# A change to a kernel

A Trainium2 kernel in raw Bass. Each change is traced through the code before it is run; then its result is given, and at the end why.

## The inputs

From the reference program:

~~~python
kernel_name = 'mk_adj_ffn_d2_adj_256_6cd0a5'
~~~

The reference program's inputs, by name, type and shape:

~~~text
x: float32 [4096, 256]
adj: float32 [4096, 4096]
L0_gnn_W: float32 [256, 256]
L0_gnn_B: float32 [256]
L0_ffn_W_in: float32 [256, 1160]
L0_ffn_conv_w: float32 [640, 4]
L0_ffn_conv_b: float32 [640]
L0_ffn_dt_bias: float32 [8]
L0_ffn_A_log: float32 [8]
L0_ffn_D: float32 [8]
L0_ffn_norm_w: float32 [512]
L0_ffn_W_out: float32 [512, 256]
L0_ffn_W_lin: float32 [256, 256]
L0_ffn_b_lin: float32 [256]
L1_gnn_gcn_w: float32 [256, 256]
L1_gnn_gcn_b: float32 [256]
L1_gnn_ln_g: float32 [256]
L1_gnn_ln_b: float32 [256]
L1_gnn_w_in: float32 [256, 1024]
L1_gnn_conv_w: float32 [512, 4]
L1_gnn_conv_b: float32 [512]
L1_gnn_w_xp: float32 [512, 48]
L1_gnn_w_dt: float32 [16, 512]
L1_gnn_b_dt: float32 [512]
L1_gnn_A_log: float32 [512, 16]
L1_gnn_D_skip: float32 [512]
L1_gnn_w_out: float32 [512, 256]
L1_ffn_Wr: float32 [256, 8]
L1_ffn_br: float32 [8]
L1_ffn_W1: float32 [8, 256, 512]
L1_ffn_b1: float32 [8, 512]
L1_ffn_W2: float32 [8, 512, 256]
L1_ffn_b2: float32 [8, 256]
L1_ffn_gamma: float32 [256]
L1_ffn_beta: float32 [256]
~~~

## The kernel

This version passes the check below. Parts that the changes do not touch are left out, as marked.

~~~python
import numpy as np
import concourse.bass as bass
from concourse import mybir
from contextlib import ExitStack
F32 = mybir.dt.float32
U32 = mybir.dt.uint32
ALU = mybir.AluOpType
ACT = mybir.ActivationFunctionType
AX = mybir.AxisListType
N, D, TB = 4096, 256, 512
NB = N // TB
NJ = N // 128
# ... lines 13 to 19 left out
for _name, _n in (("cw0", 24), ("cb0", 6), ("cw1", 16), ("cb1", 4), ("D0", 4), ("nw", 4), ("blin", 2), ("gcnb", 2),
                  ("lng", 2), ("lnb", 2), ("bdt", 4), ("A1", 64), ("D1", 4), ("gamma", 2), ("beta", 2)):
    COLS[_name] = (_at, _n)
    _at += _n
NCOL = _at
HALVED = COLS["D0"][0]
NROW = 256 + 32 + 8
class Line:
    def __init__(self, sem):
        self.sem, self.count, self.ops = sem, 0, []
    def __call__(self, fn, *after, signal=True):
        self.ops.append((list(after), fn, self.sem if signal else None, 1))
        self.count += signal
        return (self.sem, self.count) if signal else None
    def dma(self, lane, out, in_, *after, **kw):
        lane.count += 16
        self.ops.append((list(after), lambda e: e.dma_start(out, in_, **kw), lane.sem, 16))
        return (lane.sem, lane.count)
    def play(self, engine):
        seen = {}
        for after, fn, sem, step in self.ops:
            for s, value in flat(after):
                if seen.get(id(s), 0) < value:
                    seen[id(s)] = value
                    engine.wait_ge(s, value)
# ... lines 45 to 50 stand in the diff
def flat(after):
    for a in after:
        if a is None:
            continue
        if isinstance(a, list):
            yield from flat(a)
        else:
            yield a
class Slot:
    def __init__(self, buf):
        self.buf, self.free = buf, []
class Ring:
    def __init__(self, bufs):
        self.slots, self.at = [Slot(b) for b in bufs], 0
    def take(self):
        s = self.slots[self.at % len(self.slots)]
        self.at += 1
        assert s.free is not None, "the slot has no reader yet"
        over, s.free = s.free, None
        return s, over
def build(nc, t):
    with ExitStack() as ctx:
        def sem(name):
            return ctx.enter_context(nc.semaphore(name))
        def sb(c, name, shape, dt=F32):
            return c.enter_context(nc.sbuf_tensor(name, shape, dt))
        PE, DVE, SCA, POOL, SP = (Line(sem(n)) for n in ("s_pe", "s_dve", "s_act", "s_pool", "s_sp"))
        lanes = {}
        def lane(name):
            if name not in lanes:
                lanes[name] = Lane(sem("d_" + name))
            return lanes[name]
        def mm(out, lhsT, rhs, start, stop, *after, signal=False, skip=False):
            return PE(lambda e: e.matmul(out, lhsT, rhs, start=start, stop=stop, skip_group_check=skip),
                      *after, signal=signal)
        def tr(out, in_, ident, *after, signal=False):
            return PE(lambda e: e.transpose(out, in_, ident), *after, signal=signal)
        table = [None]
        def act(out, in_, func, *after, scale=1.0, bias=0.0, accum=None):
            need = {ACT.Ln: LNEXP, ACT.Exp: LNEXP, ACT.Tanh: TANH, ACT.Gelu: GELU}.get(func)
            if need is not None and table[0] != need:
                table[0] = need
                SCA(lambda e: e.preload_act_table_set(need), signal=False)
            if accum is None:
                return SCA(lambda e: e.activation(out, in_, func, bias=bias, scale=scale), *after)
            return SCA(lambda e: e.activation(out, in_, func, bias=bias, scale=scale, accum_out=accum), *after)
        def tt(line, out, a, b, op, *after):
            return line(lambda e: e.tensor_tensor(out, a, b, op), *after)
        def ts(line, out, a, s1, s2, op0, op1, *after):
            if op1 is None:
                return line(lambda e: e.tensor_scalar(out, a, s1, None, op0), *after)
            return line(lambda e: e.tensor_scalar(out, a, s1, s2, op0, op1), *after)
        def stt(out, a, s, b, op0, op1, *after):
            return DVE(lambda e: e.scalar_tensor_tensor(out, a, s, b, op0, op1), *after)
        def barrier():
            now = [(l.sem, l.count) for l in (PE, DVE, SCA, POOL) if l.count]
            now += [(l.sem, l.count) for l in lanes.values() if not l.sem in raw_sems]
            return now
        P = [ctx.enter_context(nc.psum_tensor(f"ps{i}", [128, 512], F32)) for i in range(8)]
        consts = sb(ctx, "consts", [128, 5, 128])
# ... lines 111 to 117 stand in the diff
        c_tok = SP.dma(lane("consts"), consts[:, :, :], t["consts"])
        k_tok = SP.dma(lane("cols"), cols[:, :], t["cols"])
        k_tok = ts(DVE, cols[:, 0:HALVED], cols[:, 0:HALVED], 0.5, None, ALU.mult, None, k_tok)
        NCH = NB * NJ // 2
        raw_tok = {}
        raw_lanes = [lane(f"raw{i}") for i in range(4)]
        raw_sems = [l.sem for l in raw_lanes]
        def load_raw(g, *after):
            if g >= 2 * NCH:
                return
            ib, q = divmod(g % NCH, NJ // 2)
            raw_tok[g] = SP.dma(raw_lanes[g % 4], raw[g % 4][:, :, :], t["adjT"][ib, :, 2 * q:2 * q + 2, :], *after)
        for g in range(4):
            load_raw(g)
        def layer_norm(take, x, xc, sq, r, x_tok, free):
            m, over = take()
            for k in range(2):
                tok = mm(m.buf[:, :], avg, x[:, k, :], k == 0, k == 1, over, x_tok, c_tok, signal=k == 1)
            sub = tt(DVE, xc[:, :, :], x[:, :, :], m.buf[:, None, :].broadcast_to([128, 2, TB]), ALU.subtract, tok, free)
            m.free = [sub]
            yield
            s = act(sq[:, :, :], xc[:, :, :], ACT.Square, sub, free)
            v, over = take()
            for k in range(2):
                tok = mm(v.buf[:, :], avg, sq[:, k, :], k == 0, k == 1, over, s, signal=k == 1)
            yield
            l = act(r[:, :], v.buf[:, :], ACT.Ln, tok, free, bias=EPS)
            v.free = [l]
            l = act(r[:, :], r[:, :], ACT.Exp, l, scale=-0.5)
            yield
            done[0] = tt(DVE, xc[:, :, :], xc[:, :, :], r[:, None, :].broadcast_to([128, 2, TB]), ALU.mult, l)
        done = [None]
        def run(gen):
# ... lines 151 to 157 stand in the diff
        Wc = sb(cA, "Wc", [128, 4, D])
# ... lines 159 to 173 stand in the diff
        rdA = sb(cA, "rdA", [128, 8, 128])
        E = [sb(cA, f"E{i}", [128, 8, 128]) for i in range(2)]
        xdt = [sb(cA, f"xdt{i}", [128, 512]) for i in range(2)]
        xdec = sb(cA, "xdec", [128, 512])
        bn = sb(cA, "bn", [128, 64])
        cbm = sb(cA, "cbm", [128, 128])
        tmp = sb(cA, "tmp", [128, 512])
        Y2 = sb(cA, "Y2", [128, 4, 512])
        YT = sb(cA, "YT", [128, 4, TB])
        h0 = sb(cA, "hs0", [64, 512])
        hd = sb(cA, "hd", [64, 512])
        w0_tok = SP.dma(lane("W0"), W0[:, :, :], t["W0"])
        rows_tok = SP.dma(lane("rows"), rows[:, :], t["rows"].broadcast_to([128, NROW]))
# ... lines 187 to 189 left out
        ring = Ring(P[2:8])
        take = ring.take
# ... lines 192 to 197 left out
        for m in range(4):
            b, over = take()
            for k in range(2):
                tok = mm(b.buf[:, 0:256], woutT[:, k, m * 128:(m + 1) * 128], YT[:, k, 0:256], k == 0, k == 1,
                         over, wout_tok, wlin_tok, signal=k == 1)
# ... lines 203 to 218 left out
        P_free = [[], []]
        P_tok = [None, None]
        msg1_tok = {}
        def product_a(ib):
            if ib == 0:
                prep_a(0)
                prep_a(1)
            for q in range(NJ // 2):
                g = ib * (NJ // 2) + q
                prep_a(g + 2)
# ... lines 229 to 235 stand in the diff
                            P_tok[d] = tok
                    if l == 0:
                        yield
                w_free[g] = tok
                yield
        x_free = []
        def messages_0(ib, xb, xc, sq, rr, ln):
            x_tok = SP.dma(lane("x" + ln), xb[:, :, :], t["xT"][:, :, ib * TB:(ib + 1) * TB], bufs.get(ln))
            yield from layer_norm(take, xb, xc, sq, rr, x_tok, bufs.get(ln))
            xn = done[0]
            yield
            last = []
            for s in range(4):
                b, over = take()
# ... lines 250 to 256 stand in the diff
            bufs[ln] = last
        bufs = {}
        p = product_a(0)
        second = (cc[:, 0:2, :], cc[:, 2:4, :], cc[:, 4:6, :], th[:, 0, :])
        for pair in range(NB // 2):
            one_, two = messages_0(2 * pair, xb, xc, sq, rr, "a"), messages_0(2 * pair + 1, *second, "b")
            next(one_)
            live = [one_, two]
            while live:
                for gen in list(live):
                    if next(gen, "end") == "end":
                        live.remove(gen)
            for _ in range(8):
                next(p, None)
        run(p)
# ... lines 272 to 286 stand in the diff
            for s in range(4):
                for k in range(2):
# ... lines 289 to 295 stand in the diff
            a = act(av, av, ACT.Ln, a, bias=1.0)
            dt_tok = stt(dt, v, 0.0, av, ALU.max, ALU.add, a)
            dA_tok = tt(DVE, dA.rearrange("p (c h) -> p c h", c=4), dt.rearrange("p (c h) -> p c h", c=4),
                        Abc[:, None, :].broadcast_to([128, 4, 8]), ALU.mult, dt_tok, a_tok)
            yield
            cv = []
            for m in range(6):
                w = 128 if m < 4 else 64
                c0 = 512 + 128 * m if m < 4 else 1024 + 64 * (m - 4)
                b, over = take()
                for k in range(2):
                    tok = mm(b.buf[0:w, :], Win[:, k, c0:c0 + w], xc[:, k, :], k == 0, k == 1, over, signal=k == 1)
                a = act(xbc[0:w, m, 3:TB + 3], b.buf[0:w, :], ACT.Identity, tok, halo_tok)
# ... lines 309 to 315 stand in the diff
                yield
            halo_tok = [POOL(lambda e: e.tensor_copy(xbc[:, 0:4, 0:3], xbc[:, 0:4, TB:TB + 3]), cv),
                        POOL(lambda e: e.tensor_copy(xbc[0:64, 4:6, 0:3], xbc[0:64, 4:6, TB:TB + 3]), cv)]
            for s in range(4):
                b, over = take()
# ... lines 321 to 328 stand in the diff
            tf = free["th"]
            for what, w in ((cc[:, 0:2, :], 128), (cc[:, 2:4, :], 128), (cc[0:64, 4:6, :], 64),
                            (z[:, 0:2, :], 128), (z[:, 2:4, :], 128)):
                a = act(th[0:w, :, :], what, ACT.Tanh, cv, zt, tf)
# ... lines 333 to 348 stand in the diff
                Es, xd = E[s % 2], xdt[s % 2]
                rd = tt(POOL, rdA[:, :, :], tri[:, None, :].broadcast_to([128, 8, 128]),
                        dA[:, 8 * s:8 * s + 8, None].broadcast_to([128, 8, 128]), ALU.mult, dA_tok, rd_free)
                seg = []
                for i in range(2):
                    b, over = take()
                    rd_free = mm(b.buf[:, :], trig, rdA[:, 4 * i:4 * i + 4, :].rearrange("p h l -> p (h l)"), True, True,
                                 over, rd, signal=True)
                    a = act(Es[:, 4 * i:4 * i + 4, :].rearrange("p h l -> p (h l)"), b.buf[:, :], ACT.Exp, rd_free,
                            free.get(("E", s % 2)))
# ... lines 359 to 384 left out
                off = mm(Yo.buf[:, :], cc[0:64, 5, ts_], h0[:, :], True, True, over, h_tok, signal=True)
                Y, over = take()
                for m in range(4):
                    mm(Y.buf[:, m * 128:(m + 1) * 128], cc[:, m, ts_], diagD[:, m, :], m == 0, False, over, dd_tok,
                       skip=True)
                for h in range(8):
                    dia = mm(Y.buf[:, h * 64:(h + 1) * 64], Es[:, h, :], xd[:, h * 64:(h + 1) * 64], False, h == 7,
                             M_tok, xd_tok, signal=h == 7, skip=True)
                free[("E", s % 2)] = dia
                S, over = take()
                st = mm(S.buf[0:64, :], bn[:, :], xdec[:, :], True, True, over, bn_tok, xdec_tok, signal=True)
# ... lines 396 to 402 stand in the diff
                a = tt(DVE, tmp[:, :], tmp[:, :], Y.buf[:, :], ALU.add, a, dia)
# ... lines 404 to 416 stand in the diff
                y3 = ts(DVE, Y2[:, s, :], Y2[:, s, :], rms[:, s:s + 1], None, ALU.mult, None, rms_tok)
                b, over = take()
                for m in range(4):
                    tok = tr(b.buf[:, m * 128:(m + 1) * 128], Y2[:, s, m * 128:(m + 1) * 128], ident, over, y3,
                             signal=m == 3)
                yt = act(YT[:, :, s * 128:(s + 1) * 128], b.buf[:, :].rearrange("p (m l) -> p m l", m=4), ACT.Identity,
                         tok, free.get("YT"))
# ... lines 424 to 426 left out
            free["Y2"] = tok
            for m in range(2):
                b, over = take()
                for k in range(4):
                    tok = mm(b.buf[:, :], Wc[:, k, m * 128:(m + 1) * 128], YT[:, k, :], k == 0, k == 3, over, yt, wc_tok,
                             signal=k == 3)
                x2 = stt(xb[:, m, :], b.buf[:, :], col("blin", m), xb[:, m, :], ALU.add, ALU.add, tok)
                b.free = [x2]
# ... lines 435 to 452 stand in the diff
        raw_free = {}
        def product_b(ib):
            for q in range(NJ // 2):
                g = NCH + ib * (NJ // 2) + q
# ... lines 457 to 463 stand in the diff
                            P_tok[d] = tok
                    if l == 0:
# ... lines 466 to 487 stand in the diff
        w1 = sb(cB, "w1", [128, 2, 1024])
        wxp = sb(cB, "wxp", [128, 4, 48])
        wdt = sb(cB, "wdt", [16, 512])
        wo1 = sb(cB, "wo1", [128, 4, D])
        sums = sb(cB, "sums", [128, 2, NB])
        u = [sb(cB, f"u{i}", [128, 4, TB]) for i in range(2)]
# ... lines 494 to 504 stand in the diff
        x3 = sb(cB, "x3", [128, 2, TB])
# ... lines 506 to 517 stand in the diff
        wo1_tok = SP.dma(lane("wo1"), wo1[:, :, :], t["wo1"], over_a)
        w_tok1 = ts(DVE, w1[:, :, 512:1024], w1[:, :, 512:1024], 0.5, None, ALU.mult, None, w_tok1, over_a)
        A1 = cols[:, COLS["A1"][0]:COLS["A1"][0] + 64]
        a = act(A1, A1, ACT.Exp, k_tok)
        A1_tok = ts(DVE, A1, A1, -1.0, None, ALU.mult, None, a)
        halo1 = [POOL(lambda e: e.memset(xcb[:, :, 0:3], 0.0), over_a)]
        hst_tok = [POOL(lambda e: e.memset(hst[:, :, :], 0.0), over_a)]
# ... lines 525 to 538 stand in the diff
                xn = ts(DVE, hb[:, k, :], hb[:, k, :], col("lng", k), col("lnb", k), ALU.mult, ALU.add, a)
            yield
            cv = []
            for m in range(4):
                b, over = takeb()
                for k in range(2):
                    tok = mm(b.buf[:, :], w1[:, k, m * 128:(m + 1) * 128], hb[:, k, :], k == 0, k == 1, over, xn, w_tok1,
                             signal=k == 1)
                a = act(xcb[:, m, 3:TB + 3], b.buf[:, :], ACT.Identity, tok, halo1)
# ... lines 548 to 558 left out
            for m in range(4):
                b, over = takeb()
                for k in range(2):
                    tok = mm(b.buf[:, :], w1[:, k, 512 + m * 128:640 + m * 128], hb[:, k, :], k == 0, k == 1, over,
                             signal=k == 1)
                zt = act(sz[p][:, m, :], b.buf[:, :], ACT.Identity, tok, fb.get(("sz", p)))
# ... lines 565 to 568 left out
            for i in range(4):
                what = (u[p], sz[p])[i // 2][:, 2 * (i % 2):2 * (i % 2) + 2, :]
                a = act(th1[:, :, :], what, ACT.Tanh, cv, zt, tf)
                a = stt(what, th1[:, :, :], 1.0, what, ALU.add, ALU.mult, a)
                tf = [a]
                if i == 1:
                    u_tok[ib] = a
                if i == 3:
                    sz_tok[ib] = a
            yield
            b, over = takeb()
            for k in range(4):
                tok = mm(b.buf[0:48, :], wxp[:, k, :], u[p][:, k, :], k == 0, k == 3, over, u_tok[ib], wxp_tok,
# ... lines 582 to 589 stand in the diff
                         signal=True)
                v = ts(DVE, dtt[p][:, m, :], b.buf[:, :], col("bdt", m), None, ALU.add, None, tok, fb.get(("dt", p)))
                b.free = [v]
                if m % 2 == 0:
                    yield
                    continue
                what = dtt[p][:, m - 1:m + 1, :]
                a = act(th1[:, :, :], what, ACT.Abs, v, tf)
                a = act(th1[:, :, :], th1[:, :, :], ACT.Exp, a, scale=-1.0)
                a = act(th1[:, :, :], th1[:, :, :], ACT.Ln, a, bias=1.0)
                yield
                dt1_tok[ib] = stt(what, what, 0.0, th1[:, :, :], ALU.max, ALU.add, a)
                tf = [dt1_tok[ib]]
# ... lines 603 to 667 stand in the diff
        out_toks = []
        x3_free = [over_a]
        xs_tok, xn3_tok = {}, {}
        sum_toks = []
        def post_b(ib):
            nonlocal x3_free
            p = ib % 2
            blk = slice(ib * TB, (ib + 1) * TB)
            x_tok = SP.dma(lane("x3"), x3[:, :, :], t["x2"][:, :, blk], x2_tok[ib], x3_free)
            for m in range(2):
                b, over = takeb()
                for k in range(4):
                    tok = mm(b.buf[:, :], wo1[:, k, m * 128:(m + 1) * 128], u[p][:, k, :], k == 0, k == 3, over,
                             gate_tok[ib], wo1_tok, signal=k == 3)
                x_tok = tt(DVE, x3[:, m, :], x3[:, m, :], b.buf[:, :], ALU.add, tok, x_tok)
                b.free = [x_tok]
                yield
            fb[("u", p)] = [tok]
            xs_tok[ib] = SP.dma(lane(f"x3s{ib}"), t["x3"][:, :, blk], x3[:, :, :], x_tok)
            yield from layer_norm(takeb, x3, x3, sq1, r1, [x_tok], [xs_tok[ib]])
            xn = done[0]
            sum_toks.append(DVE(lambda e: e.tensor_reduce(sums[:, :, ib], x3[:, :, :], AX.X, ALU.add), xn))
            xn3_tok[ib] = SP.dma(lane(f"xn3{ib}"), t["xn3"][:, :, blk], x3[:, :, :], xn)
            x3_free = [xn3_tok[ib], sum_toks[-1]]
            yield
# ... lines 693 to 714 stand in the diff
        cC = ExitStack()
        mean = sb(cC, "mean", [128, 2])
        Wr = sb(cC, "Wr", [128, 2, 8])
        br = sb(cC, "br", [1, 8])
        q = sb(cC, "q", [1, 16, 8])
# ... lines 720 to 722 left out
        W2 = sb(cC, "W2", [128, 2, 4, D])
# ... lines 724 to 726 left out
        xn = [sb(cC, f"xn{i}", [128, 2, TB]) for i in range(3)]
# ... lines 728 to 744 left out
        for ib in range(3):
            load_c(ib)
        a = DVE(lambda e: e.tensor_reduce(mean[:, :], sums[:, :, :], AX.X, ALU.add), over_b, sum_toks)
        b, over = takec()
# ... lines 749 to 759 left out
        b.free = [a]
# ... lines 761 to 773 left out
        b, over = takec()
        tok = mm(b.buf[:, 0:2], one[0:1, :], row[11][:, 0:2], True, True, over, a, signal=True)
        tw_tok = DVE(lambda e: e.tensor_copy(tw[:, :], b.buf[:, 0:2]), tok)
        b.free = [tw_tok]
        e_tok = []
        for k in range(2):
# ... lines 780 to 786 left out
            SP.ops.append(([idx_tok], first, ln.sem, 16))
            e_tok.append((ln.sem, ln.count))
            for name, dst, pat in (("b1", b1[:, k, :], "o p m -> p (o m)"), ("W2", W2[:, k, :, :], "o p k f -> p (o k) f"),
# ... lines 790 to 792 left out
                SP.ops.append(([], lambda e, name=name, dst=dst, pat=pat, got=got: e.dma_start(
                    dst, t[name][bass.ds(got["v"], 1)].rearrange(pat)), ln.sem, 16))
                e_tok.append((ln.sem, ln.count))
# ... lines 796 to 833 left out
        for ib in range(NB):
# ... lines 835 to 845 left out
        def _(e):
# ... lines 847 to 849 left out
            for ln in lanes.values():
                e.wait_ge(ln.sem, ln.count)
# ... lines 852 to 863 left out
def kernel(**inputs):
# ... lines 865 to 880 left out
    parts = {
# ... lines 882 to 891 left out
    arrays = {
        "xT": tiles(a["x"].T),
# ... lines 894 to 898 left out
        "Wlin": tiles(a["L0_ffn_W_lin"]), "Wg": tiles(a["L1_gnn_gcn_w"]), "w1": tiles(a["L1_gnn_w_in"]),
# ... lines 900 to 902 left out
        "W2": a["L1_ffn_W2"].reshape(8, 4, 128, 256).transpose(0, 2, 1, 3),
        "b1": a["L1_ffn_b1"].reshape(8, 4, 128).transpose(0, 2, 1),
        "b2": a["L1_ffn_b2"].reshape(8, 2, 128).transpose(0, 2, 1),
    }
    arrays = {"in_" + k: np.ascontiguousarray(v) for k, v in arrays.items()}
# ... lines 908 to 914 stand in the diff
    r = run_bass_kernel_spmd(nc, [arrays], core_ids=[0])
    got = r.results[0]["out_0"]
    return np.ascontiguousarray(got.transpose(2, 1, 0).reshape(N, D))
~~~

## The check

Each version is built for the chip and then run in the instruction-level simulator with its race detector on. The run must end, and the outputs must be finite and agree with the reference within bounds. A version can fail by a data race, a semaphore race, a deadlock, NaN or inf, wrong values, a read of memory that it has not written, or a refusal by the build. The simulator fills memory that was never written with NaN and refuses most reads of bytes that still belong to an earlier tile. The race detector takes semaphore waits and drains, with what follows from them, as order. Queue order serves between TensorE's matmuls and transposes, except in the row-tile case below; on another engine it does not order a compute instruction's write after an earlier compute instruction's read, whatever the distance. It also counts as data races, when nothing orders them, two engines on one PSUM bank and 32-partition quadrant, reads included; two matmuls from different row tiles of one tiling mode into one bank and quadrant; and two Pool instructions in which different Q7 cores both read or both write the same 16 partitions, the cores being counted from each operand's start partition. A wait on an engine's compute instruction covers its earlier compute instructions. Most reads of SBUF or PSUM bytes last written under another tensor's name are refused, padding included.

## Change 1, to the kernel above

~~~diff
--- before.py
+++ after.py
@@ -45,6 +45,18 @@
             ins = fn(engine)
             if sem is not None:
                 ins.then_inc(sem, step)
+def weave(*parts):
+    live = [[0, n, g] for g, n in parts]
+    while live:
+        part = min(live, key=lambda p: (p[0] + 1) / p[1])
+        part[0] += 1
+        if next(part[2], "end") == "end":
+            live.remove(part)
+def steps(gen, n):
+    for _ in range(n):
+        if next(gen, "end") == "end":
+            return
+        yield
 class Lane:
     def __init__(self, sem):
         self.sem, self.count = sem, 0
@@ -111,7 +123,7 @@
         ident, tri, trig, avg, one = (consts[:, i, :] for i in range(5))
         cols = sb(ctx, "cols", [128, NCOL])
         raw = [sb(ctx, f"raw{i}", [128, 2, TB]) for i in range(4)]
-        msg2 = sb(ctx, "msg2", [128, NJ, D])
+        msg = sb(ctx, "msg", [128, NJ, D])
         def col(name, i=0, n=1):
             a = COLS[name][0] + i
             return cols[:, a:a + n]
@@ -151,7 +163,6 @@
             for _ in gen:
                 pass
         cA = ExitStack()
-        msg1 = sb(cA, "msg1", [128, NJ, D])
         wgt = [sb(cA, f"wgt{i}", [128, 2, TB]) for i in range(3)]
         W0 = sb(cA, "W0", [128, 2, D])
         Win = sb(cA, "Win", [128, 2, 1160])
@@ -159,15 +170,18 @@
         rows = sb(cA, "rows", [128, NROW])
         Bbc, dtb, Abc = rows[:, 0:256], rows[:, 256:288], rows[:, 288:296]
         diagD = sb(cA, "diagD", [128, 4, 128])
-        xb = sb(cA, "xb", [128, 2, TB])
+        xbs = [sb(cA, f"xb{i}", [128, 2, TB]) for i in range(2)]
+        xb = xbs[0]
         xc = sb(cA, "xc", [128, 2, TB])
         sq = sb(cA, "sq", [128, 2, TB])
         rr = sb(cA, "rr", [128, TB])
         xbc = sb(cA, "xbc", [128, 6, TB + 3])
-        cc = sb(cA, "cc", [128, 6, TB])
+        ccs = [sb(cA, f"cc{i}", [128, 6, TB]) for i in range(2)]
+        cc = ccs[0]
         th = sb(cA, "th", [128, 2, TB])
-        z = sb(cA, "z", [128, 4, TB])
-        sm = sb(cA, "sm", [128, 8, 32])
+        zs = [sb(cA, f"z{i}", [128, 4, TB]) for i in range(2)]
+        sms = [sb(cA, f"sm{i}", [128, 4, 32]) for i in range(2)]
+        mst = sb(cA, "mst", [128, 4, D])
         ecd = sb(cA, "ecd", [128, 3, 4, 8])
         ms = sb(cA, "ms", [128, 4])
         rms = sb(cA, "rms", [128, 4])
@@ -229,7 +243,7 @@
                 for l in range(2):
                     j = 2 * q + l
                     for d in range(2):
-                        tok = mm(P[d][:, :], msg1[:, j, d * 128:(d + 1) * 128], wgt[g % 3][:, l, :], j == 0, j == NJ - 1,
+                        tok = mm(P[d][:, :], msg[:, j, d * 128:(d + 1) * 128], wgt[g % 3][:, l, :], j == 0, j == NJ - 1,
                                  w_tok[g], msg1_tok[j], P_free[d] if j == 0 else None,
                                  signal=(l == 1 and d == 1) or j == NJ - 1)
                         if j == NJ - 1:
@@ -250,7 +264,7 @@
                 for k in range(2):
                     tok = mm(b.buf[:, 0:256], xc[:, k, s * 128:(s + 1) * 128], W0[:, k, :], k == 0, k == 1,
                              over, xn, w0_tok, signal=k == 1)
-                msg1_tok[4 * ib + s] = tt(DVE, msg1[:, 4 * ib + s, :], b.buf[:, 0:256], Bbc, ALU.add, tok, rows_tok)
+                msg1_tok[4 * ib + s] = tt(DVE, msg[:, 4 * ib + s, :], b.buf[:, 0:256], Bbc, ALU.add, tok, rows_tok)
                 b.free = [msg1_tok[4 * ib + s]]
                 last = [tok]
                 yield
@@ -272,15 +286,20 @@
         h_tok, h_read = zero_tok, []
         x2_tok, msg2_tok = {}, {}
         halo_tok = zero_tok
-        free = {"xb": bufs["a"], "xc": bufs["a"], "cc": bufs["b"], "th": bufs["b"]}
-        def mamba_a(ib):
-            nonlocal h_tok, h_read, halo_tok
-            x_tok = SP.dma(lane("xa"), xb[:, :, :], t["xT"][:, :, ib * TB:(ib + 1) * TB], free["xb"])
+        free = {("xb", 0): bufs["a"], "xc": bufs["a"], ("cc", 0): bufs["b"], "th": bufs["b"]}
+        x1_tok, pre_tok = {}, {}
+        def evac_a(ib):
+            p = ib % 2
+            a = SP.dma(lane(f"xb{p}"), xbs[p][:, :, :], t["xT"][:, :, ib * TB:(ib + 1) * TB], free.get(("xb", p)))
             for k in range(2):
-                x_tok = tt(DVE, xb[:, k, :], xb[:, k, :], P[k][:, :], ALU.add, x_tok, P_tok[k])
-                P_free[k] = [x_tok]
-            yield
-            yield from layer_norm(take, xb, xc, sq, rr, x_tok, free["xc"])
+                a = tt(DVE, xbs[p][:, k, :], xbs[p][:, k, :], P[k][:, :], ALU.add, a, P_tok[k])
+                P_free[k] = [a]
+            x1_tok[ib] = a
+        def pre_a(ib):
+            nonlocal halo_tok
+            p = ib % 2
+            xb, cc, z, sm = xbs[p], ccs[p], zs[p], sms[p]
+            yield from layer_norm(take, xb, xc, sq, rr, x1_tok[ib], free["xc"])
             xn = done[0]
             yield
             b, over = take()
@@ -289,7 +308,7 @@
                     tok = mm(b.buf[:, 8 * s:8 * s + 8], xc[:, k, s * 128:(s + 1) * 128], Win[:, k, 1152:1160],
                              k == 0, k == 1, over, xn, win_tok, signal=k == 1)
             v, av, dt, dA = sm[:, 0, :], sm[:, 1, :], sm[:, 2, :], sm[:, 3, :]
-            a = tt(DVE, v, b.buf[:, 0:32], dtb, ALU.add, tok, rows_tok, free.get("sm"))
+            a = tt(DVE, v, b.buf[:, 0:32], dtb, ALU.add, tok, rows_tok, free.get(("sm", p)))
             b.free = [a]
             a = act(av, v, ACT.Abs, a)
             a = act(av, av, ACT.Exp, a, scale=-1.0)
@@ -309,7 +328,7 @@
                 b.free = [a]
                 c = cc[0:w, m, :]
                 a = ts(DVE, c, xbc[0:w, m, 0:TB], col("cw0", 4 * m)[0:w, :], col("cb0", m)[0:w, :],
-                       ALU.mult, ALU.add, a, k_tok, free["cc"])
+                       ALU.mult, ALU.add, a, k_tok, free.get(("cc", p)))
                 for k in range(1, 4):
                     a = stt(c, xbc[0:w, m, k:k + TB], col("cw0", 4 * m + k)[0:w, :], c, ALU.mult, ALU.add, a)
                 cv.append(a)
@@ -321,8 +340,10 @@
                 for k in range(2):
                     tok = mm(b.buf[:, :], xc[:, k, s * 128:(s + 1) * 128], Win[:, k, 0:512], k == 0, k == 1, over,
                              signal=k == 1)
-                zt = act(z[:, s, :], b.buf[:, :], ACT.Identity, tok, free.get("z"))
+                zt = act(z[:, s, :], b.buf[:, :], ACT.Identity, tok, free.get(("z", p)))
                 b.free = [zt]
+                if s == 1:
+                    yield
             free["xc"] = [tok]
             yield
             sil, ztok = [], []
@@ -333,16 +354,24 @@
                 a = stt(what, th[0:w, :, :], 1.0, what, ALU.add, ALU.mult, a)
                 tf = [a]
                 sil.append(a)
+                if what is not z[:, 2:4, :] and len(sil) in (2, 3):
+                    yield
             free["th"] = tf
-            sil_tok = sil[2]
-            z_tok = sil[4]
-            yield
+            pre_tok[ib] = (sil[2], sil[4], dt_tok, dA_tok)
+            yield
+        def ssd_a(ib):
+            nonlocal h_tok, h_read
+            p = ib % 2
+            xb, cc, z, sm = xbs[p], ccs[p], zs[p], sms[p]
+            dt, dA = sm[:, 2, :], sm[:, 3, :]
+            sil_tok, z_tok, dt_tok, dA_tok = pre_tok[ib]
             b, over = take()
             for i, w in enumerate((tri, trig, one)):
                 tok = mm(b.buf[:, 32 * i:32 * i + 32], w, dA, True, True, over, dA_tok, signal=i == 2)
             ecd_tok = act(ecd[:, :, :, :].rearrange("p a c h -> p (a c h)"), b.buf[:, 0:96], ACT.Exp, tok, free.get("ecd"))
             b.free = [ecd_tok]
             ms_tok = []
+            tmp_free = free.get("tmp")
             rd_free = free.get("rdA")
             for s in range(4):
                 ts_ = slice(s * 128, (s + 1) * 128)
@@ -396,7 +425,7 @@
                 free["xdec"], free["bn"] = st, st
                 free[("xdt", s % 2)] = [dia, xdec_tok]
                 a = tt(DVE, tmp[:, :].rearrange("p (h q) -> p h q", h=8), Yo.buf[:, :].rearrange("p (h q) -> p h q", h=8),
-                       ecd[:, 0, s, :, None].broadcast_to([128, 8, 64]), ALU.mult, off, ecd_tok)
+                       ecd[:, 0, s, :, None].broadcast_to([128, 8, 64]), ALU.mult, off, ecd_tok, tmp_free)
                 Yo.free = [a]
                 h_tok = tt(DVE, h0[:, :], hd[:, :], S.buf[0:64, :], ALU.add, st, hd_tok, off)
                 S.free = [h_tok]
@@ -404,13 +433,12 @@
                 Y.free = [a]
                 a = tt(DVE, Y2[:, s, :], tmp[:, :], z[:, s, :], ALU.mult, a, z_tok, free.get("Y2"), wc_tok)
                 a = act(tmp[:, :], Y2[:, s, :], ACT.Square, a, accum=ms[:, s:s + 1])
-                free_tmp = a
+                tmp_free = [a]
                 ms_tok.append(a)
-                DVE(lambda e: e.memset(sm[:, 7, 0:1], 0.0), free_tmp)
-                yield
-            free["cc"], free["z"], free["rdA"] = [dia, off], [a], rd_free
+                yield
+            free[("cc", p)], free[("z", p)], free["rdA"] = [dia, off], [a], rd_free
             free["ecd"] = [st, h_tok, a, xdec_tok]
-            free["sm"] = [rd_free, h_tok]
+            free[("sm", p)] = [rd_free, h_tok]
             a = act(rms[:, :], ms[:, :], ACT.Ln, ms_tok, scale=1.0 / 512, bias=EPS)
             rms_tok = act(rms[:, :], rms[:, :], ACT.Exp, a, scale=-0.5)
             for s in range(4):
@@ -435,18 +463,27 @@
                 yield
             free["YT"] = tok
             x2_tok[ib] = SP.dma(lane(f"x2_{ib}"), t["x2"][:, :, ib * TB:(ib + 1) * TB], xb[:, :, :], x2)
-            yield from layer_norm(take, xb, xc, sq, rr, x2, free["xc"])
+            yield
+            yield from layer_norm(take, xb, Y2[:, 0:2, :], Y2[:, 2:4, :], tmp, x2, [free["Y2"], tmp_free])
             xn = done[0]
-            free["xb"] = [xn, x2_tok[ib]]
-            yield
+            free[("xb", p)] = [xn, x2_tok[ib]]
+            free["tmp"] = [xn]
+            yield
+            a = None
             for s in range(4):
                 b, over = take()
                 for k in range(2):
-                    tok = mm(b.buf[:, 0:256], xc[:, k, s * 128:(s + 1) * 128], Wg[:, k, :], k == 0, k == 1,
+                    tok = mm(b.buf[:, 0:256], Y2[:, k, s * 128:(s + 1) * 128], Wg[:, k, :], k == 0, k == 1,
                              over, xn, wg_tok, signal=k == 1)
-                msg2_tok[4 * ib + s] = act(msg2[:, 4 * ib + s, :], b.buf[:, 0:256], ACT.Identity, tok)
-                b.free = [msg2_tok[4 * ib + s]]
-            free["xc"] = [tok]
+                if ib < NB - 2:
+                    a = act(mst[:, s, :], b.buf[:, 0:256], ACT.Identity, tok, free.get("mst"))
+                else:
+                    a = msg2_tok[4 * ib + s] = act(msg[:, 4 * ib + s, :], b.buf[:, 0:256], ACT.Identity, tok, last_a[0])
+                b.free = [a]
+            free["Y2"] = [tok]
+            if ib < NB - 2:
+                m2_tok[ib] = SP.dma(lane(f"m2_{ib}"), t["m2"][:, 4 * ib:4 * ib + 4, :], mst[:, :, :], a)
+                free["mst"] = [m2_tok[ib]]
             yield
         Wg = W0
         wg_tok = SP.dma(lane("W0"), W0[:, :, :], t["Wg"], bufs["a"], bufs["b"])
@@ -457,7 +494,7 @@
                 for l in range(2):
                     j = 2 * q + l
                     for d in range(2):
-                        tok = mm(P[d][:, :], msg2[:, j, d * 128:(d + 1) * 128], raw[g % 4][:, l, :], j == 0, j == NJ - 1,
+                        tok = mm(P[d][:, :], msg[:, j, d * 128:(d + 1) * 128], raw[g % 4][:, l, :], j == 0, j == NJ - 1,
                                  raw_tok[g], msg2_tok[j], P_free[d] if j == 0 else None,
                                  signal=(l == 1 and d == 1) or j == NJ - 1)
                         if j == NJ - 1:
@@ -466,22 +503,30 @@
                         yield
                 load_raw(g + 4, tok)
                 yield
-        STEPS_A = 34
+        m2_tok, last_a = {}, [None]
+        evac_a(0)
+        p1 = product_a(1)
+        weave((pre_a(0), 14), (p1, 32))
         for ib in range(NB):
-            side = product_a(ib + 1) if ib + 1 < NB else product_b(0)
-            limit = 32 if ib + 1 < NB else 28
-            gone = 0
-            for i, _ in enumerate(mamba_a(ib)):
-                want = min(limit, (i + 1) * limit // STEPS_A)
-                while gone < want:
-                    next(side)
-                    gone += 1
-            while gone < limit:
-                next(side)
-                gone += 1
+            parts = [(ssd_a(ib), 22)]
             if ib + 1 < NB:
-                run(side)
-        run(side)
+                evac_a(ib + 1)
+                parts.append((pre_a(ib + 1), 15))
+            if ib + 2 < NB:
+                parts.append((product_a(ib + 2), 32))
+            elif ib + 2 == NB:
+                last_a[0] = list(P_tok)
+                for b in range(NB - 2):
+                    tok = SP.dma(lane(f"m2_{b}"), msg[:, 4 * b:4 * b + 4, :], t["m2"][:, 4 * b:4 * b + 4, :],
+                                 m2_tok[b], P_tok)
+                    for s in range(4):
+                        msg2_tok[4 * b + s] = tok
+                pb = product_b(0)
+                parts.append((steps(pb, 12), 12))
+            else:
+                parts.append((steps(pb, 16), 16))
+            weave(*parts)
+        run(pb)
         over_a = barrier()
         cA.close()
         cB = ExitStack()
@@ -494,11 +539,12 @@
         sz = [sb(cB, f"sz{i}", [128, 4, TB]) for i in range(2)]
         dtt = [sb(cB, f"dt{i}", [128, 4, TB]) for i in range(2)]
         du = sb(cB, "du", [128, 4, TB])
-        bcr = [sb(cB, f"bc{i}", [128, 2, 2, TB]) for i in range(3)]
-        dAr = Ring([sb(cB, f"dA{i}", [128, 2, TB]) for i in range(2)])
-        dBr = Ring([sb(cB, f"dB{i}", [128, 2, TB]) for i in range(2)])
-        hr = Ring([sb(cB, f"h{i}", [128, 2, TB]) for i in range(2)])
-        hst = sb(cB, "hst", [128, 4, 16])
+        bcr = [sb(cB, f"bc{i}", [128, 4, TB]) for i in range(2)]
+        dBr = Ring([sb(cB, f"dB{i}", [128, TB]) for i in range(4)])
+        hr = Ring([sb(cB, f"h{i}", [128, 4, TB]) for i in range(3)])
+        acc = sb(cB, "acc", [128, 4, TB])
+        Ct = [sb(cB, f"Ct{i}", [128, 4, 48]) for i in range(2)]
+        hst = sb(cB, "hst", [128, 16, 4])
         xcb = sb(cB, "xcb", [128, 4, TB + 3])
         hb = sb(cB, "hb", [128, 2, TB])
         sq1 = sb(cB, "sq1", [128, 2, TB])
@@ -506,12 +552,10 @@
         r1 = sb(cB, "r1", [128, TB])
         th1 = sb(cB, "th1", [128, 2, TB])
         dbc = sb(cB, "dbc", [48, TB])
-        ring_b = Ring(P[2:4])
-        for s, o in zip(ring_b.slots, ring.slots[0:2]):
+        ring_b, dAr, hTr = Ring(P[2:4]), Ring(P[4:6]), Ring(P[6:8])
+        for s, o in zip(ring_b.slots + dAr.slots + hTr.slots, ring.slots):
             s.free = o.free
         takeb = ring_b.take
-        yb = P[4:8]
-        y_free = [o.free for o in ring.slots[2:6]]
         w_tok1 = SP.dma(lane("w1"), w1[:, :, :], t["w1"], over_a)
         wxp_tok = SP.dma(lane("wxp"), wxp[:, :, :], t["wxp"], over_a)
         wdt_tok = SP.dma(lane("wdt"), wdt[:, :], t["wdt"], over_a)
@@ -525,14 +569,16 @@
         SCA(lambda e: e.activation(th1[:, 0, 0:1], cols[:, 0:1], ACT.Identity), over_a)
         fb = {}
         u_tok, sz_tok, dt1_tok, bcs_tok = {}, {}, {}, {}
-        h_prev = {(m, n): hst_tok for m in range(4) for n in range(8)}
+        h_prev = {n: hst_tok for n in range(16)}
+        hb_tok = {}
+        def evac_b(ib):
+            for k in range(2):
+                hb_tok[ib] = act(hb[:, k, :], P[k][:, :], ACT.Relu, P_tok[k], fb.get("hb"), k_tok, bias=col("gcnb", k))
+                P_free[k] = [hb_tok[ib]]
         def pre_b(ib):
             nonlocal halo1
             p = ib % 2
-            for k in range(2):
-                hbt = act(hb[:, k, :], P[k][:, :], ACT.Relu, P_tok[k], fb.get("hb"), k_tok, bias=col("gcnb", k))
-                P_free[k] = [hbt]
-            yield
+            hbt = hb_tok[ib]
             yield from layer_norm(takeb, hb, hb, sq1, r1, hbt, None)
             a = done[0]
             for k in range(2):
@@ -582,8 +628,15 @@
                          signal=k == 3)
             db = act(dbc[:, :], b.buf[0:48, :], ACT.Identity, tok, fb.get("dbc"))
             b.free = [db]
-            bcs_tok[ib] = SP.dma(lane("bcs"), t["bc"][ib], dbc[16:48, :], db)
-            yield
+            bcs_tok[ib] = SP.dma(lane("bcs"), t["bc"][ib], dbc[16:32, :], db)
+            yield
+            b, over = takeb()
+            for s in range(4):
+                tok = tr(b.buf[:, 48 * s:48 * s + 48], dbc[:, s * 128:(s + 1) * 128], ident[0:48, 0:48], over, db,
+                         signal=s == 3)
+            ct_tok[ib] = act(Ct[p][:, :, :].rearrange("p a n -> p (a n)"), b.buf[:, 0:192], ACT.Identity, tok,
+                             fb.get(("Ct", p)))
+            b.free = [ct_tok[ib]]
             for m in range(4):
                 b, over = takeb()
                 tok = mm(b.buf[:, :], wdt[:, m * 128:(m + 1) * 128], dbc[0:16, :], True, True, over, db, wdt_tok,
@@ -603,65 +656,85 @@
                 yield
             fb["dbc"] = [tok, bcs_tok[ib]]
             fb["th"] = tf
-        bc_tok, bc_free = {}, {}
+        bc_tok, bc_free, ct_tok = {}, {}, {}
         def load_bc(i):
-            ib, n = divmod(i, 8)
-            if ib >= NB:
-                return
-            src = t["bc"][ib].rearrange("(w n) s -> w n s", w=2)[:, 2 * n:2 * n + 2, :]
-            toks = []
-            for w in range(2):
-                toks.append(SP.dma(lane(f"bc{w}{i % 3}"), bcr[i % 3][:, w, :, :],
-                                   src[w:w + 1, :, :].broadcast_to([128, 2, TB]), bcs_tok[ib], bc_free.get(i - 3)))
-            bc_tok[i] = toks
+            ib, n = divmod(i, 4)
+            if ib < NB:
+                src = t["bc"][ib][4 * n:4 * n + 4, :].rearrange("(o n) s -> o n s", o=1)
+                bc_tok[i] = SP.dma(lane(f"bc{i % 2}"), bcr[i % 2][:, :, :], src.broadcast_to([128, 4, TB]), bcs_tok[ib],
+                                   bc_free.get(i - 2))
         def scan_b(ib):
             p = ib % 2
-            for k in range(3 if ib == 0 else 0):
-                load_bc(k)
-            if ib:
-                for k in range(3):
-                    load_bc(8 * ib + k)
+            load_bc(4 * ib)
+            load_bc(4 * ib + 1)
             du_tok = {}
             for m in range(4):
-                du_tok[m] = tt(DVE, du[:, m, :], dtt[p][:, m, :], u[p][:, m, :], ALU.mult, dt1_tok[ib], u_tok[ib],
+                du_tok[m] = tt(POOL, du[:, m, :], dtt[p][:, m, :], u[p][:, m, :], ALU.mult, dt1_tok[ib], u_tok[ib],
                                fb.get("du"))
-            for n in range(8):
-                i = 8 * ib + n
-                bc = bcr[i % 3]
+            held = {}
+            acc_tok = fb.get("acc")
+            def gather(n):
+                nonlocal acc_tok
+                hh, h_toks = held.pop(n)
+                new = []
+                for s in range(4):
+                    b, over = hTr.take()
+                    for m in range(4):
+                        tok = tr(b.buf[:, m * 128:(m + 1) * 128], hh.buf[:, m, s * 128:(s + 1) * 128], ident, over,
+                                 h_toks[m], signal=m == 3)
+                    c = Ct[p][:, s, 32 + n:33 + n]
+                    if n == 0:
+                        a = ts(DVE, acc[:, s, :], b.buf[:, :], c, None, ALU.mult, None, tok, ct_tok[ib], acc_tok)
+                    else:
+                        a = stt(acc[:, s, :], b.buf[:, :], c, acc[:, s, :], ALU.mult, ALU.add, tok, acc_tok[s])
+                    b.free = [a]
+                    new.append(a)
+                    yield
+                acc_tok = new
+                hh.free = [tok, h_prev[n]]
+            for n in range(17):
+                if n < 16:
+                    i = 4 * ib + n // 4
+                    hh, over_h = hr.take()
+                    toks = []
+                g = gather(n - 1) if n else iter(())
                 for m in range(4):
-                    dB, over = dBr.take()
-                    db_tok = tt(POOL, dB.buf[:, :, :], du[:, m, None, :].broadcast_to([128, 2, TB]), bc[:, 0, :, :],
-                                ALU.mult, du_tok[m], bc_tok[i], over)
-                    dA_, over = dAr.take()
-                    for j in range(2):
-                        q = 16 * m + 2 * n + j
-                        da_tok = act(dA_.buf[:, j, :], dtt[p][:, m, :], ACT.Exp, dt1_tok[ib], A1_tok, over,
+                    if n < 16:
+                        dB, over = dBr.take()
+                        db_tok = tt(POOL, dB.buf[:, :], du[:, m, :], bcr[i % 2][:, n % 4, :], ALU.mult, du_tok[m],
+                                    bc_tok[i], over)
+                        dA_, over = dAr.take()
+                        q = 16 * m + n
+                        da_tok = act(dA_.buf[:, :], dtt[p][:, m, :], ACT.Exp, dt1_tok[ib], A1_tok, over,
                                      scale=A1[:, q:q + 1])
-                    hh, over = hr.take()
-                    for j in range(2):
-                        s_tok = DVE(lambda e, hh=hh, dA_=dA_, dB=dB, j=j, m=m, n=n: e.tensor_tensor_scan(
-                            hh.buf[:, j, :], dA_.buf[:, j, :], dB.buf[:, j, :], hst[:, m, 2 * n + j:2 * n + j + 1],
-                            ALU.mult, ALU.add), da_tok, db_tok, h_prev[m, n], over)
-                    dB.free, dA_.free = [s_tok], [s_tok]
-                    h_prev[m, n] = [DVE(lambda e, hh=hh, m=m, n=n: e.tensor_copy(
-                        hst[:, m, 2 * n:2 * n + 2], hh.buf[:, :, TB - 1]), s_tok)]
-                    c_ = tt(DVE, hh.buf[:, :, :], hh.buf[:, :, :], bc[:, 1, :, :], ALU.mult, s_tok, bc_tok[i],
-                            h_prev[m, n])
-                    for j in range(2):
-                        tok = mm(yb[m][:, :], ident, hh.buf[:, j, :], n == 0 and j == 0, n == 7 and j == 1,
-                                 c_, y_free[m] if n == 0 and j == 0 else None, signal=j == 1)
-                    hh.free = [tok]
-                    y_tok[m] = tok
+                        s_tok = DVE(lambda e, hh=hh, dA_=dA_, dB=dB, m=m, n=n: e.tensor_tensor_scan(
+                            hh.buf[:, m, :], dA_.buf[:, :], dB.buf[:, :], hst[:, n, m:m + 1],
+                            ALU.mult, ALU.add), da_tok, db_tok, h_prev[n], over_h)
+                        dB.free, dA_.free = [s_tok], [s_tok]
+                        toks.append(s_tok)
+                    next(g, None)
                     yield
-                bc_free[i] = [db_tok, c_]
-                if n < 5:
-                    load_bc(i + 3)
+                run(g)
+                if n < 16:
+                    h_prev[n] = [act(hst[:, n, :], hh.buf[:, :, TB - 1], ACT.Identity, toks)]
+                    held[n] = (hh, toks)
+                    if n % 4 == 3:
+                        bc_free[i] = [db_tok]
+                        if n < 11:
+                            load_bc(i + 2)
             fb["du"] = [db_tok]
             fb[("dt", p)] = [da_tok, du_tok[3]]
+            fb[("Ct", p)] = acc_tok
             for m in range(4):
-                a = stt(u[p][:, m, :], u[p][:, m, :], col("D1", m), yb[m][:, :], ALU.mult, ALU.add, y_tok[m], du_tok[m])
-                y_free[m] = [a]
+                b, over = hTr.take()
+                for s in range(4):
+                    tok = tr(b.buf[:, s * 128:(s + 1) * 128], acc[:, s, m * 128:(m + 1) * 128], ident, over, acc_tok[s],
+                             signal=s == 3)
+                a = stt(u[p][:, m, :], u[p][:, m, :], col("D1", m), b.buf[:, :], ALU.mult, ALU.add, tok, du_tok[m])
+                b.free = [a]
                 g_tok = tt(DVE, u[p][:, m, :], u[p][:, m, :], sz[p][:, m, :], ALU.mult, a, sz_tok[ib])
+                yield
+            fb["acc"] = [tok]
             fb[("sz", p)] = [g_tok]
             gate_tok[ib] = g_tok
         y_tok, gate_tok = {}, {}
@@ -693,22 +766,20 @@
         def chain(*gens):
             for g in gens:
                 yield from g
-        run(pre_b(0))
+        evac_b(0)
+        weave((pre_b(0), 29), (product_b(1), 32))
         for ib in range(NB):
-            parts = []
+            parts = [(scan_b(ib), 74)]
+            sides = []
             if ib >= 1:
-                parts.append(post_b(ib - 1))
+                sides.append(post_b(ib - 1))
             if ib + 1 < NB:
-                parts += [product_b(ib + 1), pre_b(ib + 1)]
-            side = chain(*parts)
-            total = 32 + 33 + 8
-            gone = 0
-            for i, _ in enumerate(scan_b(ib)):
-                want = (i + 1) * total // 31
-                while gone < want:
-                    next(side, None)
-                    gone += 1
-            run(side)
+                evac_b(ib + 1)
+                sides.append(pre_b(ib + 1))
+            parts.append((chain(*sides), 34))
+            if ib + 2 < NB:
+                parts.append((product_b(ib + 2), 34))
+            weave(*parts)
         run(post_b(NB - 1))
         over_b = barrier()
         cB.close()
@@ -908,7 +979,7 @@
     nc = bacc.Bacc("TRN2", target_bir_lowering=False, num_devices=1)
     t = {k[3:]: nc.dram_tensor(k, v.shape, mybir.dt.from_np(v.dtype), kind="ExternalInput").ap()
          for k, v in arrays.items()}
-    for name, shape in (("x2", (128, 2, N)), ("x3", (128, 2, N)), ("xn3", (128, 2, N)), ("bc", (NB, 32, TB))):
+    for name, shape in (("x2", (128, 2, N)), ("x3", (128, 2, N)), ("xn3", (128, 2, N)), ("m2", (128, NJ, D)), ("bc", (NB, 16, TB))):
         t[name] = nc.dram_tensor("tmp_" + name, shape, F32, kind="Internal").ap()
     t["out"] = nc.dram_tensor("out_0", (128, 2, N), F32, kind="ExternalOutput").ap()
     build(nc, t)
~~~

### Trace

**Step 1. The hunks in order.**
- `weave` and `steps` are new helpers that interleave generators while the code is emitted.
- `msg1` and `msg2` become one `msg` [128, 32, 256] in the outer context.
- `xb`, `cc`, `z` and `sm` become pairs indexed by `p`, and `mst` [128, 4, 256] is new.
- `product_a` and `messages_0` now use `msg`.
- `mamba_a` is split into `evac_a`, `pre_a` and `ssd_a`. The memset that carried a wait on `tmp` is replaced by `tmp_free`.
- The second layer norm of phase A uses `Y2` and `tmp` as scratch. Blocks 0..5 of the messages go to DRAM `m2`; blocks 6 and 7 go straight into `msg`.
- `product_b` reads `msg`. The phase A loop is rewoven and loads `m2` back.
- Phase B puts `dAr` in PSUM banks 4-5 and `hTr` in banks 6-7, adds `acc` and `Ct`, and rewrites `scan_b`, `pre_b` and the driver.
- DRAM gains `m2`, and `bc` shrinks to 16 rows.

**Step 2. Space in phase B.** The outer context holds consts 2560, cols 142*4 = 568, raw 16384 and msg 32768, which is 52280 bytes per partition. The cB tensors are w1 8192, wxp 768, wdt 2048, wo1 4096, sums 64, u, sz and dtt 49152, du 8192, bcr 16384, dB 8192, h 24576, acc 8192, Ct 1536, hst 256, xcb 8240, hb 4096, sq1 4096, x3 4096, r1 2048, th1 4096, dbc 2048. Their sum is 160368, so the total is 212648. The Trainium skill's SBUF page gives about 208 KiB usable, or 212992. It fits, with little left. Phase A drops 32 KiB of `msg1` from cA and gains 28 KiB (xb 4, cc 12, z 8, mst 4; sm unchanged), so it shrinks.

**Step 3. Does `P_free` order the new interleaving of the products?** `evac_a(0)` is emitted after `run(p)`, so `P_tok` holds product 0. `product_a(1)` then starts with `P_free` from that evacuation. At trip `ib`, `evac_a(ib + 1)` precedes the weave that starts `product_a(ib + 2)`. At `ib` = 6, `evac_a(7)` precedes `pb`. `weave` runs each part until "end", so `P_tok` is complete at the next `evac_a`. This holds.

**Step 4. `tmp` and `Y2` as norm scratch.** The subtraction writes `Y2[:, 0:2, :]` after `[free["Y2"], tmp_free]`, where `free["Y2"]` is the last PE transpose that reads `Y2`. `Ln` writes `tmp` after the same list. The message matmuls close with `free["Y2"] = [tok]`, and `free["tmp"] = [xn]` is waited on at the next first write of `tmp`. Within the s loop `tmp_free = [a]` names the Square that wrote `tmp`, doing the removed memset's job. `done[0]` is read with no yield after it is set, so two interleaved norms do not swap tokens.

**Step 5. Ring holds across yields.** `layer_norm` holds `v` over one yield. By the weave keys, `pre_a`'s step 2 falls at 2/15 and step 3 at 3/15; `ssd_a`'s steps 3 and 4 (3/22, 4/22) lie between. Six takes there would trip `assert s.free is not None`. How the takes fall into those steps depends on lines 359 to 384, which are left out, so no finding rests on this.

**Step 6. Which blocks of `msg` does `pb` read, and when?** `steps(pb, 12)` emits q = 0..5, j = 0..11. The 16 steps at `ib` = 7 emit q = 6..13, j = 12..27, and `run(pb)` ends with j = 28..31. Blocks 0..5 have `msg2_tok` from the reload, block 6 from `ssd_a(6)` and block 7 from `ssd_a(7)`. Every key exists when it is read.

**Step 7. What does the reload wait for?** At `ib` = 6 the code runs `last_a[0] = list(P_tok)`, a copy, and then, for b = 0..5:
`tok = SP.dma(lane(f"m2_{b}"), msg[...], t["m2"][...], m2_tok[b], P_tok)`.
The last argument is the list `P_tok` itself. `Line.dma` stores `(list(after), ...)`. That copies the outer tuple only, so the stored element is still the same list object. Are tokens resolved here or later? `play` does `for s, value in flat(after)`, and `flat` opens nested lists at that time with `isinstance(a, list)`. The values are therefore those of `P_tok` when SP's ops are played.

**Step 8. Does `P_tok` change in between?** `P_tok = [None, None]` is created once in the printed code. `product_a` and `product_b` both assign `P_tok[d] = tok` in place at j == NJ - 1. After the reload is recorded, `product_b(0)` through `product_b(7)` all overwrite both entries. `play` takes an engine handle, which the printed code has only in the engine functions near the end (the `def _(e):` region around line 846), after the phases have been recorded; the lines between are left out. So the wait recorded for block 0 becomes s_pe >= the count of the last matmul of `product_b(7)`, not of `product_a(7)`.

Other deferred lists were checked for the same hazard. `P_free[k]`, `free[...]`, `tf` and `b.free` are rebound to new lists, not mutated. `cv` and `ms_tok` are complete when passed. `evac_a` and `evac_b` pass `P_tok[k]`, a tuple. `last_a[0]` is a copy. Only the reload passes the live list.

**Step 9. Follow the wait.** SP reaches the reload of b = 0 with its waits: m2_0 >= 16, then s_pe at the final `product_b(7)` count. PE's first matmul of `product_b(0)` at j = 0 waits on `msg2_tok[0]`, which is lane m2_0 at 32, raised only by that reload. PE issues in order and cannot pass it, so s_pe never reaches the later count. SP is stopped too, so later raw loads, phase B weights and stores never go out. The cycle is SP on PE, and PE on SP's DMA, under every schedule.

**Step 10. Phase B, briefly.** `dbc` rows 0..47 are all written before the 48-partition transposes, and `ident[0:48, 0:48]` matches. `bc` carries rows 16..31 and C comes through `Ct` columns 32..47, which agrees with `Ct[p][:, s, 32 + n:33 + n]`. Pool's `db_tok` reads and writes SBUF only; `dAr` in PSUM is written by ScalarE and read by VectorE. Nothing here is met before step 9.

**Step 11. Weighing.** One fault is certain: the reload of `msg` waits on a list that is mutated until the last product, so it waits for work that needs its own data. The ring assertion is only possible. Emission itself completes, since all tokens exist, so the build should go through. The forecast is a hang at the sixth phase A hand-over, with SP and PE waiting on each other.

Verdict before the run: it deadlocks (chance of passing: 4 in 100).

### Result

The version deadlocked.

~~~text
DeadlockException: Deadlock detected!
simulate(): machine quiescent with 42 timeline(s) still parked — deadlock:
  core 0 I-14852: parked on SemWait { wait: SyncWait { sync_type: semaphore, id: 101, ant_name: Some("s_dve"), wait_mode: sem_ge_imm, wait_value: Some(690), wait_reg: None }, receive_overhead_ns: 8 }
  core 0 I-17052: parked on SemWait { wait: SyncWait { sync_type: semaphore, id: 101, ant_name: Some("s_dve"), wait_mode: sem_ge_imm, wait_value: Some(683), wait_reg: None }, receive_overhead_ns: 8 }
[cut]
~~~

## Trying a fix

Steps 7 to 9 found it: the reload's `P_tok` is a live list, read at `play`. The printed waits, `s_dve` at 690 and 683, are likely downstream; the list is cut before any SP wait. The repair must give the reload the tokens of `product_a(7)`, which `last_a[0]` already holds.

~~~diff
--- before.py
+++ after.py
@@ -519,5 +519,5 @@
                 for b in range(NB - 2):
                     tok = SP.dma(lane(f"m2_{b}"), msg[:, 4 * b:4 * b + 4, :], t["m2"][:, 4 * b:4 * b + 4, :],
-                                 m2_tok[b], P_tok)
+                                 m2_tok[b], last_a[0])
                     for s in range(4):
                         msg2_tok[4 * b + s] = tok
~~~

`last_a[0]` is a copy that nothing mutates, so every printed wait now names work recorded earlier and the cycle is gone. The reload still follows the last reads of `msg` by `product_a(7)` and each `m2` store. No space or count changes. The risk is a fault the hang hid: phase B's rewritten scan, its PSUM rings and the hand-over to phase C have not run yet, and some of their lines are left out. Chance of passing: 80 in 100.

The patched version passed the check.

The run confirms the cause, and the check found no second fault behind it; the patched version was not run on a chip. The patch cures the fault: the reload waits for the end of `product_a(7)`, the last reader of the old `msg`. That is somewhat later than the early blocks need, since their last reads come before j = 31, but it is the order that the change set out to make, and no part of the change is given up. `list(after)` in `__call__` and `dma` stays shallow, so another live list could bring the slip back.

## Why change 1 failed

The deciding rule comes from the code: a token list handed to an operation must not change between its recording and `play`, because `play` opens inner lists only when it runs. Before the change the same shallow `list(after)` was harmless, since the printed calls passed `P_tok[k]`, a tuple. A chip would hang too (not run): the Trainium skill's page "Debugging Trainium Hangs" lists unsatisfiable semaphore waits as a cause of hangs.

The trace in hindsight. Steps 7 to 9 decided it. The space sums of step 2 (52280, 160368) and the step counts of step 6 recompute correctly.

One slip, in step 11: "a hang at the sixth phase A hand-over". The reload is issued in the trip with `ib` = 6, which is the seventh.

Step 8 rested on left-out lines for the moment at which `play` runs; the deadlock and the repair support it. Step 5 left a possible ring assertion open. The failing version reached the simulator, and the patched version makes the same takes and passes, so that doubt is settled: neither trips it.

To carry over. When a change passes a mutable token list to code that records operations and resolves waits later, check whether the list is mutated in place before emission, and recompute the wait from its final contents.
